# A change to a kernel

A Trainium2 kernel in Tile. Each change is traced through the code before it is run; then its result is given, and at the end why.

## The inputs

From the reference program:

~~~python
kernel_name = 'mk_conv_preact_d2_conv_nchw256_f8a961'
def setup_inputs(seed: int = 0):
    np.random.seed(seed)
    _w = jnp.asarray
    def _rec_inputs():
        import jax
        import jax.numpy as jnp
        _gk = jax.random.key(seed)
        x = -0.0002928 + 1 * jax.random.normal(jax.random.fold_in(_gk, 1), (4, 256, 64, 64), jnp.float32)
        return x
    x = _rec_inputs()
    def _L0_conv_setup():
        import jax, jax.numpy as jnp
        import numpy as np
        from jax import lax
        NUM_HEADS = 8
        HEAD_DIM = 32
        DIM = NUM_HEADS * HEAD_DIM
        SR = 2
        B, H, W = (4, 64, 64)
        key = jax.random.key(seed)
        ks = jax.random.split(key, 6)
        x = jax.random.normal(ks[0], (B, DIM, H, W), dtype=jnp.float32)
        Wq = jax.random.normal(ks[1], (DIM, DIM), dtype=jnp.float32) * (1.0 / np.sqrt(DIM))
        Wk = jax.random.normal(ks[2], (DIM, DIM, SR, SR), dtype=jnp.float32) * (1.0 / np.sqrt(DIM * SR * SR))
        Wv = jax.random.normal(ks[3], (DIM, DIM, SR, SR), dtype=jnp.float32) * (1.0 / np.sqrt(DIM * SR * SR))
        rel_h = jax.random.normal(ks[4], (1, NUM_HEADS, HEAD_DIM, 1, H // SR), dtype=jnp.float32)
        rel_w = jax.random.normal(ks[5], (1, NUM_HEADS, HEAD_DIM, W // SR, 1), dtype=jnp.float32)
        return {'x': x, 'Wq': Wq, 'Wk': Wk, 'Wv': Wv, 'rel_h': rel_h, 'rel_w': rel_w}
    _L0_conv_all = _L0_conv_setup()
    _L0_conv_in = {k: v for k, v in _L0_conv_all.items() if k in ('Wq', 'Wk', 'Wv', 'rel_h', 'rel_w', )}
    del _L0_conv_all
    def _L1_conv_setup():
        import jax, jax.numpy as jnp
        import numpy as np
        from jax import lax
        DIM = 256
        NUM_HEADS = 8
        AREA = 4
        HEAD_DIM = DIM // NUM_HEADS
        def _conv1x1(x, w, b):
            return jnp.einsum('bchw,oc->bohw', x, w) + b[None, :, None, None]
        def _dwconv7(x, w, b):
            y = lax.conv_general_dilated(x, w, window_strides=(1, 1), padding=[(3, 3), (3, 3)], dimension_numbers=('NCHW', 'OIHW', 'NCHW'), feature_group_count=x.shape[1])
            return y + b[None, :, None, None]
        key = jax.random.key(seed)
        ks = jax.random.split(key, 7)
        B, C, H, W = (4, DIM, 64, 64)
        x = jax.random.normal(ks[0], (B, C, H, W), dtype=jnp.float32)
        s = 0.02
        w_qkv = jax.random.normal(ks[1], (3 * C, C), dtype=jnp.float32) * s
        b_qkv = jnp.zeros((3 * C,), dtype=jnp.float32)
        w_pe = jax.random.normal(ks[2], (C, 1, 7, 7), dtype=jnp.float32) * s
        b_pe = jnp.zeros((C,), dtype=jnp.float32)
        w_proj = jax.random.normal(ks[3], (C, C), dtype=jnp.float32) * s
        b_proj = jnp.zeros((C,), dtype=jnp.float32)
        return {'x': x, 'w_qkv': w_qkv, 'b_qkv': b_qkv, 'w_pe': w_pe, 'b_pe': b_pe, 'w_proj': w_proj, 'b_proj': b_proj}
    _L1_conv_all = _L1_conv_setup()
    _L1_conv_in = {k: v for k, v in _L1_conv_all.items() if k in ('w_qkv', 'b_qkv', 'w_pe', 'b_pe', 'w_proj', 'b_proj', )}
    del _L1_conv_all
    return {
        "x": x,
        "L0_conv_Wq": _L0_conv_in["Wq"],
        "L0_conv_Wk": _L0_conv_in["Wk"],
        "L0_conv_Wv": _L0_conv_in["Wv"],
        "L0_conv_rel_h": _L0_conv_in["rel_h"],
        "L0_conv_rel_w": _L0_conv_in["rel_w"],
        "L1_conv_w_qkv": _L1_conv_in["w_qkv"],
        "L1_conv_b_qkv": _L1_conv_in["b_qkv"],
        "L1_conv_w_pe": _L1_conv_in["w_pe"],
        "L1_conv_b_pe": _L1_conv_in["b_pe"],
        "L1_conv_w_proj": _L1_conv_in["w_proj"],
        "L1_conv_b_proj": _L1_conv_in["b_proj"],
    }
~~~

## The kernel

This version passes the check below. Parts that the changes do not touch are left out, as marked.

~~~python
from contextlib import ExitStack
import concourse.bass as bass
import concourse.tile as tile
from concourse import mybir
from concourse.masks import make_identity
from concourse._compat import with_exitstack
FP = mybir.dt.float32
I32 = mybir.dt.int32
AF = mybir.ActivationFunctionType
ALU = mybir.AluOpType
AX = mybir.AxisListType
P = 128
B, C, HH, WW = 4, 256, 64, 64
N = HH * WW
CT = C // P
NH, HD = 8, 32
NAREA = 4
TA = N // NAREA
RA = HH // NAREA
MK = 1024
NKT = MK // P
CH = 512
NCH = N // CH
RC = CH // WW
HALO = 3
PW = WW + 2 * HALO
RP = RA + 2 * HALO
NTAP = 49
EPS = 1e-5
SCALE = HD ** -0.5
MAX_STEPS = [[0, 1], [2, 3], [4], [5], [6], [7], [], []]
LIMIT = 1e25
BLOCKS = [("A", 0), ("A", 1), ("B", 0), ("A", 2), ("B", 1), ("A", 3), ("B", 2), ("B", 3)]
UNITS = 2 * NCH
# ... lines 35 to 41 left out
    wv0: bass.AP,
    relh: bass.AP,
    relw: bass.AP,
    wqkv: bass.AP,
    bqkv: bass.AP,
    wpe: bass.AP,
    bpe: bass.AP,
    wproj: bass.AP,
    bproj: bass.AP,
    out: bass.AP,
    bad: bass.AP,
):
    nc = tc.nc
    V, S, G, T = nc.vector, nc.scalar, nc.gpsimd, nc.tensor
    const = ctx.enter_context(tc.tile_pool(name="const", bufs=1))
    pool = ctx.enter_context(tc.tile_pool(name="work", bufs=1))
    psum = ctx.enter_context(tc.tile_pool(name="psum", bufs=1, space=bass.MemoryType.PSUM))
    dram = ctx.enter_context(tc.tile_pool(name="dram", bufs=1, space=bass.MemoryType.DRAM))
# ... lines 60 to 70 stand in the diff
        xc = chunk_tile(f"{name}_{b}_{c}")
        nc.sync.dma_start(xc, xv[b][:, :, c * CH : (c + 1) * CH])
        return xc
    first = [load_chunk(0, c, "xs") for c in range(4)]
    wq0_sb = const.tile([P, CT, C], FP, name="wq0_sb")
    wk0_sb = const.tile([P, CT, 4, C], FP, name="wk0_sb")
    wv0_sb = const.tile([P, CT, 4, C], FP, name="wv0_sb")
    wqkv_sb = const.tile([P, CT, 3, C], FP, name="wqkv_sb")
    wp_sb = const.tile([P, CT, C], FP, name="wp_sb")
    S.dma_start(wk0_sb, wk0.rearrange("(t p) k o -> p t k o", p=P))
    S.dma_start(wv0_sb, wv0.rearrange("(t p) k o -> p t k o", p=P))
    S.dma_start(wq0_sb, wq0.rearrange("(t p) o -> p t o", p=P))
    relh_sb = const.tile([P, CT, 32], FP, name="relh_sb")
    relw_sb = const.tile([P, CT, 32], FP, name="relw_sb")
    S.dma_start(relh_sb, relh.rearrange("(t p) j -> p t j", p=P))
    S.dma_start(relw_sb, relw.rearrange("(t p) j -> p t j", p=P))
    G.dma_start(wqkv_sb, wqkv.rearrange("(t p) k o -> p t k o", p=P))
    G.dma_start(wp_sb, wproj.rearrange("(t p) o -> p t o", p=P))
    wpe_sb = const.tile([P, CT, NTAP], FP, name="wpe_sb")
    G.dma_start(wpe_sb, wpe.rearrange("(t p) k -> p t k", p=P))
    bqkv_sb = const.tile([P, 3, CT], FP, name="bqkv_sb")
    G.dma_start(bqkv_sb, bqkv.rearrange("k (t p) -> p k t", p=P))
    bpe_sb = const.tile([P, CT], FP, name="bpe_sb")
    G.dma_start(bpe_sb, bpe.rearrange("(t p) -> p t", p=P))
    bproj_sb = const.tile([P, CT], FP, name="bproj_sb")
    G.dma_start(bproj_sb, bproj.rearrange("(t p) -> p t", p=P))
    bpv_sb = const.tile([P, CT], FP, name="bpv_sb")
    V.tensor_add(bpv_sb, bpe_sb, bqkv_sb[:, 2, :])
    gmat = const.tile([P, P // 8, 8], FP, name="gmat")
    G.memset(gmat, 0.125)
    G.affine_select(
        out=gmat, in_=gmat, compare_op=ALU.is_ge, fill=0.0, base=0,
        pattern=[[-8, P // 8], [0, 8]], channel_multiplier=1,
    )
    G.affine_select(
        out=gmat, in_=gmat, compare_op=ALU.is_ge, fill=0.0, base=7,
# ... lines 107 to 110 left out
    G.memset(neghalf, -0.5)
    ones = const.tile([P, P], FP, name="ones")
    G.memset(ones, 1.0)
    eps = const.tile([P, 1], FP, name="eps")
    G.memset(eps, EPS)
    sums = const.tile([P, 2, len(BLOCKS) * UNITS], FP, name="sums")
    def ps_pair(name):
        return psum.tile([P, 2, CH], FP, tag="s", name=name, bufs=3)
    plan = {}
    def at(g, j, f):
        g, j = g + int(j // NKT), int(j % NKT)
        plan.setdefault((g, j), []).append(f)
    stats, norms = {}, {}
    def stats_of(key):
        if key not in stats:
            stats[key] = pool.tile([P, CT, NCH, 6], FP, tag="st", name=f"st_{key[0]}{key[1]}", bufs=3)
        return stats[key]
    def plan_norm(key, g, j):
        name = f"{key[0]}{key[1]}"
        made = {}
        def aggregate():
            for tag, cols in (("mv", 2), ("gmean", 1), ("dev", 1), ("gvar", 1), ("rstd", 1)):
                shape = [P, CT, cols] if cols > 1 else [P, CT]
                made[tag] = pool.tile(shape, FP, tag=tag, name=f"{tag}_{name}", bufs=3)
            norms[key] = made["gmean"], made["rstd"]
            mv = made["mv"]
            for t in range(CT):
                V.bn_aggr(out=mv[:, t, :], in_=stats[key][:, t].rearrange("p c s -> p (c s)"))
        def means():
            mv, mean, dev = made["mv"], made["gmean"], made["dev"]
            ps = ps_pair(f"gm_{name}")[:, 0, :CT]
            T.matmul(ps, lhsT=gmat, rhs=mv[:, :, 0], start=True, stop=True)
            S.copy(mean, ps)
            V.tensor_sub(dev, mv[:, :, 0], mean)
            V.tensor_mul(dev, dev, dev)
            V.tensor_add(dev, dev, mv[:, :, 1])
        def variances():
            ps = ps_pair(f"gv_{name}")[:, 0, :CT]
            T.matmul(ps, lhsT=gmat, rhs=made["dev"], start=True, stop=True)
            S.activation(made["gvar"], ps, AF.Identity, bias=eps)
            G.tensor_tensor(made["rstd"], made["gvar"], neghalf, ALU.pow)
        at(g, j, aggregate)
        at(g, j + 1, means)
        at(g, j + 3, variances)
    def normalize(key, dst, src, t):
        mean, rstd = norms[key]
        V.tensor_scalar(dst, src, mean[:, t : t + 1], rstd[:, t : t + 1], ALU.subtract, ALU.mult)
    qs, ks, vs, atts = {}, {}, {}, {}
    def k_tile(key):
        ks[key] = pool.tile([P, MK], FP, tag="k", name="k_" + "_".join(map(str, key)), bufs=4)
        return ks[key]
    def v_tile(key):
        vs[key] = pool.tile([P, NKT, C], FP, tag="v", name="v_" + "_".join(map(str, key)), bufs=2)
# ... lines 164 to 170 stand in the diff
            T.matmul(
                pairs[h // 2][:, h % 2, :], lhsT=k[rows, j * P : (j + 1) * P], rhs=q[rows, :],
                start=True, stop=True,
            )
# ... lines 175 to 205 stand in the diff
            nc.sync.dma_start(recs.rearrange("h (q n) -> (h q) n", n=CH // HD), few[:, 1, :])
# ... lines 207 to 215 stand in the diff
        return atts[key]
    def plan_a(b, u, prep):
        key = ("A", b)
        areas = {}
        seen = {}
        def look(c):
            seen[c] = first[c] if b == 0 and c < len(first) else load_chunk(b, c, "xs")
        def add_stats(c):
            for t in range(CT):
# ... lines 225 to 240 stand in the diff
            ps = ps_pair(f"k0ps_{b}_{a}_{qd}")[:, 0, :256]
            for n in range(8):
                t, i, w = n // 4, n // 2 % 2, n % 2
                T.matmul(
                    ps, lhsT=wk0_sb[:, t, 2 * i + w, qd * P : (qd + 1) * P],
                    rhs=taps[a][:, t, i, w], start=(n == 0), stop=(n == 7),
                )
            S.copy(ks["A", b, qd][:, a * 256 : (a + 1) * 256], ps)
        def add_position(qd):
            k = ks["A", b, qd].rearrange("p (i j) -> p i j", j=32)
            V.tensor_add(k, k, relh_sb[:, qd : qd + 1, :].to_broadcast([P, 32, 32]))
            V.tensor_add(k, k, relw_sb[:, qd, :].unsqueeze(2).to_broadcast([P, 32, 32]))
        def make_v(a, m):
            if a == 0 and m == 0:
                v_tile(key)
            ps = ps_pair(f"v0ps_{b}_{a}_{m}")[:, 0, :C]
            for n in range(8):
                t, i, w = n // 4, n // 2 % 2, n % 2
                T.matmul(
                    ps, lhsT=taps[a][:, t, i, w, m * P : (m + 1) * P],
                    rhs=wv0_sb[:, t, 2 * i + w, :], start=(n == 0), stop=(n == 7),
                )
            S.copy(vs[key][:, 2 * a + m, :], ps)
        for c in range(NCH):
            at(prep + c // 2, 4 * (c % 2), lambda c=c: look(c))
            at(prep + c // 2, 4 * (c % 2) + 3, lambda c=c: add_stats(c))
        plan_norm(key, prep + 4, 1)
        for a in range(NAREA):
            g = u - NAREA + a
            at(g - 1, 2, lambda a=a: load(a))
            at(g - 1, 5, lambda a=a: make_taps(a))
            for qd in range(2):
                at(g, 1 + 2 * qd, lambda a=a, qd=qd: make_k(a, qd))
            for m in range(2):
                at(g, 5 + 2 * m, lambda a=a, m=m: make_v(a, m))
        for qd in range(2):
# ... lines 277 to 310 stand in the diff
                lambda n=n: qs["A", b, n // 2][:, n % 2, :],
                lambda n=n: ks["A", b, n % 2],
                lambda: vs[key],
                lambda n=n: att_of(("A", b, n // 2)),
            )
            for n in range(UNITS)
        ]
    def plan_b(b, u):
        key = ("B", b)
        hs = {}
        def load(a):
            hs[a] = pool.tile([P, CT, TA], FP, tag="h", name=f"h1_{b}_{a}", bufs=3)
            for half in range(2):
                nc.sync.dma_start(hs[a][:, :, half * CH : (half + 1) * CH], xmid[b][2 * a + half])
        def norm(a):
            for t in range(CT):
                normalize(key, hs[a][:, t, :], hs[a][:, t, :], t)
        def make_k(a, qd):
            k = k_tile(("B", b, a, qd))
            ps = ps_pair(f"k1ps_{b}_{a}_{qd}")
            for half in range(2):
                for t in range(CT):
                    T.matmul(
                        ps[:, half, :], lhsT=wqkv_sb[:, t, 1, qd * P : (qd + 1) * P],
                        rhs=hs[a][:, t, half * CH : (half + 1) * CH], start=(t == 0), stop=(t == CT - 1),
                    )
            S.activation(
                k.rearrange("p (h n) -> p h n", h=2), ps, AF.Identity, bias=bqkv_sb[:, 1, qd : qd + 1]
            )
        def make_v(a, half):
            if half == 0:
                v_tile(("B", b, a))
            ps = ps_pair(f"v1ps_{b}_{a}_{half}").rearrange("p k (m c) -> p (k m) c", m=2)
            for m in range(4):
                kt = 4 * half + m
                for t in range(CT):
                    T.matmul(
                        ps[:, m, :], lhsT=hs[a][:, t, kt * P : (kt + 1) * P],
                        rhs=wqkv_sb[:, t, 2, :], start=(t == 0), stop=(t == CT - 1),
                    )
            S.copy(vs["B", b, a][:, 4 * half : 4 * half + 4, :], ps)
        def make_q(c):
            qs["B", b, c] = pool.tile([P, 2, CH], FP, tag="q", name=f"q1_{b}_{c}", bufs=2)
            ps = ps_pair(f"q1ps_{b}_{c}")
            for qd in range(2):
                for t in range(CT):
                    T.matmul(
                        ps[:, qd, :], lhsT=wqkv_sb[:, t, 0, qd * P : (qd + 1) * P],
# ... lines 359 to 361 left out
            for qd in range(2):
                S.activation(
                    qs["B", b, c][:, qd, :], ps[:, qd, :], AF.Identity, bias=bqkv_sb[:, 0, qd : qd + 1]
                )
        for a in range(NAREA):
            g = u + 4 * a
            at(g - 6, 3, lambda a=a: load(a))
            at(g - 5, 2, lambda a=a: norm(a))
            for qd in range(2):
                at(g - 4, 1 + 4 * qd, lambda a=a, qd=qd: make_k(a, qd))
            for half in range(2):
                at(g - 2 - half, 1, lambda a=a, half=half: make_v(a, 1 - half))
        for c in range(NCH):
            at(u + 2 * c - 1, 4, lambda c=c: make_q(c))
        rest = {}
        def load_rest(c):
            cv = chunk_tile(f"cv_{b}_{c}")
            xm = chunk_tile(f"xm_{b}_{c}")
            nc.sync.dma_start(cv, conv[b][c])
            nc.sync.dma_start(xm, xmid[b][c])
            rest[c] = cv, xm
        def add_conv(c):
            G.tensor_tensor(rest[c][0], rest[c][0], atts["B", b, c], ALU.add)
        def project(c):
            cv, xm = rest[c]
            ps = ps_pair(f"ops_{b}_{c}")
            for to in range(CT):
                for t in range(CT):
                    T.matmul(
                        ps[:, to, :], lhsT=wp_sb[:, t, to * P : (to + 1) * P], rhs=cv[:, t, :],
                        start=(t == 0), stop=(t == CT - 1),
                    )
            for to in range(CT):
                S.activation(cv[:, to, :], ps[:, to, :], AF.Identity, bias=bproj_sb[:, to : to + 1])
        def finish(c):
            cv, xm = rest.pop(c)
            V.tensor_add(xm, xm, cv)
# ... lines 399 to 408 stand in the diff
                lambda n=n: qs["B", b, n // 2][:, n % 2, :],
                lambda n=n: ks["B", b, n // 4, n % 2],
                lambda n=n: vs["B", b, n // 4],
                lambda n=n: att_of(("B", b, n // 2)),
# ... lines 413 to 491 stand in the diff
        u = i * UNITS
# ... lines 493 to 508 stand in the diff
    for g, j in sorted(k for k in plan if k[0] < 0):
        do(g, j)
    engines = mybir.EngineType
# ... lines 512 to 537 stand in the diff
    V.tensor_reduce(least, within, AX.X, ALU.min)
    ps = ps_pair("count")[0:1, 0, 0:1]
    T.matmul(ps, lhsT=least, rhs=ones[:, 0:1], start=True, stop=True)
    V.tensor_scalar(bad, ps, -1.0, float(P), ALU.mult, ALU.add)
class PairUnit:
    def __init__(self, group, qd, s):
        self.group, self.qd, self.s = group, qd, s
@with_exitstack
def general_path(
    ctx: ExitStack,
    tc: tile.TileContext,
    x: bass.AP,
    wq0: bass.AP,
    wk0: bass.AP,
    wv0: bass.AP,
    relh: bass.AP,
    relw: bass.AP,
# ... lines 555 to 561 left out
):
    nc = tc.nc
    V, S, G, T = nc.vector, nc.scalar, nc.gpsimd, nc.tensor
    const = ctx.enter_context(tc.tile_pool(name="gconst", bufs=1))
    pool = ctx.enter_context(tc.tile_pool(name="gwork", bufs=1))
    psum = ctx.enter_context(tc.tile_pool(name="gpsum", bufs=1, space=bass.MemoryType.PSUM))
    xv = x.rearrange("b (t p) n -> b p t n", p=P)
    ov = out.rearrange("b (t p) n -> b p t n", p=P)
    def load_x(b):
        tiles = []
        for a in range(NAREA):
            xt = pool.tile([P, CT, TA], FP, tag="x", name=f"x_{a}", bufs=5)
            nc.sync.dma_start(xt, xv[bass.ds(b, 1)].rearrange("o p t n -> p (o t) n")[:, :, a * TA : (a + 1) * TA])
            tiles.append(xt)
        return tiles
    wq0_sb = const.tile([P, CT, C], FP, name="wq0_sb")
    wk0_sb = const.tile([P, CT, 4, C], FP, name="wk0_sb")
    wv0_sb = const.tile([P, CT, 4, C], FP, name="wv0_sb")
    wqkv_sb = const.tile([P, CT, 3, C], FP, name="wqkv_sb")
    wp_sb = const.tile([P, CT, C], FP, name="wp_sb")
    S.dma_start(wk0_sb, wk0.rearrange("(t p) k o -> p t k o", p=P))
    S.dma_start(wv0_sb, wv0.rearrange("(t p) k o -> p t k o", p=P))
    S.dma_start(wq0_sb, wq0.rearrange("(t p) o -> p t o", p=P))
    relh_sb = const.tile([P, CT, 32], FP, name="relh_sb")
    relw_sb = const.tile([P, CT, 32], FP, name="relw_sb")
    S.dma_start(relh_sb, relh.rearrange("(t p) j -> p t j", p=P))
    S.dma_start(relw_sb, relw.rearrange("(t p) j -> p t j", p=P))
    G.dma_start(wqkv_sb, wqkv.rearrange("(t p) k o -> p t k o", p=P))
    G.dma_start(wp_sb, wproj.rearrange("(t p) o -> p t o", p=P))
    wpe_sb = const.tile([P, CT, 49], FP, name="wpe_sb")
    G.dma_start(wpe_sb, wpe.rearrange("(t p) k -> p t k", p=P))
    bqkv_sb = const.tile([P, 3, CT], FP, name="bqkv_sb")
    G.dma_start(bqkv_sb, bqkv.rearrange("k (t p) -> p k t", p=P))
    bpe_sb = const.tile([P, CT], FP, name="bpe_sb")
    G.dma_start(bpe_sb, bpe.rearrange("(t p) -> p t", p=P))
    bproj_sb = const.tile([P, CT], FP, name="bproj_sb")
    G.dma_start(bproj_sb, bproj.rearrange("(t p) -> p t", p=P))
    bv_row = const.tile([1, C], FP, name="bv_row")
    G.dma_start(bv_row, bqkv[2:3, :])
# ... lines 601 to 603 left out
    G.memset(gmat, 0.125)
    G.affine_select(
        out=gmat, in_=gmat, compare_op=ALU.is_ge, fill=0.0, base=0,
        pattern=[[-8, P // 8], [0, 8]], channel_multiplier=1,
    )
    G.affine_select(
        out=gmat, in_=gmat, compare_op=ALU.is_ge, fill=0.0, base=7,
# ... lines 611 to 614 left out
    G.memset(neghalf, -0.5)
    ones_row = const.tile([1, P], FP, name="ones_row")
    G.memset(ones_row, 1.0)
    def ps_small(name):
        return psum.tile([P, CH], FP, tag="m", name=name, bufs=1)
    def ps_wide(name):
        return psum.tile([P, 2, CH], FP, tag="s", name=name, bufs=3)
# ... lines 622 to 625 left out
    T.matmul(bv_ps[:, :C], lhsT=ones_row, rhs=bv_row, start=True, stop=True)
    V.tensor_copy(bv_bc, bv_ps[:, :C])
    def stats_tile(name):
        return pool.tile([P, CT, 2 * NAREA, 6], FP, tag="st", name=name, bufs=2)
    def add_stats(st, xt, a, half):
        for t in range(CT):
            V.bn_stats(out=st[:, t, 2 * a + half, :], in_=xt[:, t, half * CH : (half + 1) * CH])
    def group_stats(st, name):
# ... lines 634 to 637 left out
        T.matmul(mean_ps[:, :CT], lhsT=gmat, rhs=mv[:, :, 0], start=True, stop=True)
# ... lines 639 to 645 left out
        T.matmul(var_ps[:, :CT], lhsT=gmat, rhs=dev, start=True, stop=True)
# ... lines 647 to 649 left out
        G.tensor_tensor(rstd, var, neghalf, ALU.pow)
        return mean, rstd
    def normed(xtiles, mean, rstd, r0, r1, name):
        h = pool.tile([P, CT, RP * WW], FP, tag="h", name=f"h_{name}", bufs=2)
        for a in range(NAREA):
            lo, hi = max(r0, a * RA), min(r1, (a + 1) * RA)
            if lo < hi:
                for t in range(CT):
                    V.tensor_scalar(
                        h[:, t, (lo - r0) * WW : (hi - r0) * WW],
                        xtiles[a][:, t, (lo - a * RA) * WW : (hi - a * RA) * WW],
                        mean[:, t : t + 1], rstd[:, t : t + 1],
                        ALU.subtract, ALU.mult,
# ... lines 663 to 666 left out
    def k_tiles(name):
        tiles = pair_tiles("k", MK, 6, name)
        for kt in tiles:
            G.memset(kt[32:33, :], 1.0)
            G.memset(kt[96:97, :], 1.0)
        return tiles
    def v_tile(name):
        v = pool.tile([P, NKT, NH // 2, 3, HD], FP, tag="v", name=name, bufs=2)
        for kt in range(NKT):
            G.memset(v[:, kt, :, 1, :], 1.0)
        return v
    def by_head_pairs(ap):
        return ap.rearrange("p (g e d) -> p g e d", e=2, d=HD)
    def spread_heads(tiles, cols, ps, bias):
        for i in range(4):
            dst = tiles[i % 2][64 * (i // 2) : 64 * (i // 2) + 32, cols]
            rows = slice(32 * i, 32 * i + 32)
            if bias is None:
                (S.copy if i < 2 else V.tensor_copy)(dst, ps[rows, :])
            elif i < 2:
                S.activation(dst, ps[rows, :], AF.Identity, bias=bias[rows, :])
            else:
                V.tensor_scalar_add(dst, ps[rows, :], bias[rows, :])
    def project_heads(tiles, cols, w, h, hcols, bias, name, wide=False):
        ps = ps_any(name, wide)
        for t in range(CT):
            T.matmul(ps, lhsT=w[:, t, :], rhs=h[:, t, hcols], start=(t == 0), stop=(t == CT - 1))
        spread_heads(tiles, cols, ps, bias)
    def max_item(u, n):
        qt, half = n // 2, n % 2
# ... lines 697 to 699 left out
        for i in range(2):
            T.matmul(
# ... lines 702 to 709 left out
        V.tensor_reduce(u.nm, u.mx, AX.X, ALU.max, negate=True)
    def max_rows(u):
        ps = ps_small("nm_rows")
        for i in range(2):
            r = 32 + 64 * i
            for qt in range(4):
                T.matmul(
# ... lines 717 to 720 left out
    def probs(u, kt):
        s = ps_wide("s_exp")
        for i in range(2):
            rows = slice(64 * i, 64 * i + 33)
# ... lines 725 to 729 left out
        S.activation(p, s, AF.Exp, scale=SCALE)
        return p
    def weighted(u, av, kt, p):
        for i in range(2):
            T.matmul(
                av[64 * i : 64 * i + 64, :], lhsT=u.v[:, kt, 2 * u.qd + i, u.s : u.s + 2, :],
                rhs=p[:, i, :], start=(kt == 0), stop=(kt == NKT - 1),
            )
    def divide(u, av):
        rc = pool.tile([P, CH], FP, tag="rc", name="rc", bufs=2)
        for i in range(2):
            o = slice(64 * i + 32 * u.s, 64 * i + 32 * u.s + 32)
            d = slice(64 * i + 32 - 32 * u.s, 64 * i + 64 - 32 * u.s)
            V.reciprocal(rc[o, :], av[d, :])
            row = 32 * (u.s + 2 * i)
            V.tensor_mul(u.att[row : row + 32, u.qd, :], av[o, :], rc[o, :])
    def attend(groups, side):
        units = [PairUnit(g, g % 2, s) for g in range(len(groups)) for s in range(2)]
# ... lines 748 to 755 left out
        for ui, u in enumerate(units):
            nx = units[ui + 1] if ui + 1 < len(units) else None
            u.v, u.att = u.v_of(), u.att_of()
            av = psum.tile([P, CH], FP, tag="av", name="av", bufs=1)
            todo = side.get(ui, [])
            done = 0
            before = None
            for j in range(NKT):
# ... lines 764 to 775 left out
                before = p
# ... lines 777 to 784 left out
    def layer0(b, xs):
# ... lines 786 to 792 left out
        for a in range(NAREA):
            h = pool.tile([P, CT, RP * WW], FP, tag="h", name=f"h_0kv_{a}", bufs=2)
            taps = h[:, :, :TA].rearrange("p t (u w n) -> p t u w n", u=2, w=2)
            pixels = xs[a].rearrange("p t (i u j w) -> p t u w i j", u=2, w=2, j=32)
# ... lines 797 to 802 left out
            for qd in range(2):
# ... lines 804 to 813 left out
                for i in range(4):
                    rows = slice(32 * i, 32 * i + 32)
                    dst = ks[qd][i % 2][64 * (i // 2) : 64 * (i // 2) + 32, a * 256 : (a + 1) * 256]
# ... lines 817 to 844 left out
        def add_residual(c):
            a, half = c // 2, c % 2
            xc = xs[a][:, :, half * CH : (half + 1) * CH]
            G.tensor_tensor(xc, xc, atts[c], ALU.add)
        def finish(c):
            add_stats(st1, xs[c // 2], c // 2, c % 2)
# ... lines 851 to 868 left out
    def layer1(b, xs, st):
# ... lines 870 to 885 left out
        def make_k(a, qd, half, wide=False):
# ... lines 887 to 908 left out
        def make_pad(a, t):
            r0, r1 = rows_of(a)
            pad = pool.tile([P, RP, PW], FP, tag=f"pad{t}", name=f"pad_{a}_{t}", bufs=1)
            pads[a, t] = pad
            G.memset(pad, 0.0)
            for lo in range(r0, r1, 8):
                hi = min(lo + 8, r1)
# ... lines 916 to 923 left out
                at = lo - (a * RA - HALO)
# ... lines 925 to 929 left out
        def tap(a, n):
            dy, dx = n // 7, n % 7
            if n == 0:
                for t in range(CT):
                    accs[a, t] = pool.tile([P, TA], FP, tag=f"acc{t}", name=f"acc_{a}_{t}", bufs=1)
            src = [pads[a, t][:, dy : dy + RA, dx : dx + WW] for t in range(CT)]
            acc = [accs[a, t].rearrange("p (r w) -> p r w", w=WW) for t in range(CT)]
            w = [wpe_sb[:, t, n : n + 1] for t in range(CT)]
            if n == 0:
                V.tensor_scalar(acc[0], src[0], w[0], bpe_sb[:, 0:1], ALU.mult, ALU.add)
                S.activation(acc[1], src[1], AF.Identity, bias=bpe_sb[:, 1:2], scale=w[1])
                return
            V.scalar_tensor_tensor(acc[0], src[0], w[0], acc[0], ALU.mult, ALU.add)
            tmp = pool.tile([P, TA], FP, tag="tmp", name="tmp", bufs=2)
            S.activation(tmp.rearrange("p (r w) -> p r w", w=WW), src[1], AF.Copy, scale=w[1])
            G.tensor_tensor(accs[a, 1], accs[a, 1], tmp, ALU.add)
# ... lines 946 to 949 left out
        def finish(a, half):
            cols = slice(half * CH, (half + 1) * CH)
            for t in range(CT):
                acc = accs[a, t][:, cols]
                G.tensor_tensor(acc, acc, atts[2 * a + half][:, t, :], ALU.add)
            o = att_tile(f"o_{a}_{half}")
            for to in range(CT):
                ps = ps_small(f"ops_{a}_{half}_{to}")
                for t in range(CT):
                    T.matmul(
                        ps, lhsT=wp_sb[:, t, to * P : (to + 1) * P], rhs=accs[a, t][:, cols],
                        start=(t == 0), stop=(t == CT - 1),
                    )
                V.scalar_tensor_tensor(
                    o[:, to, :], ps, bproj_sb[:, to : to + 1], xs[a][:, to, cols], ALU.add, ALU.add
                )
            nc.sync.dma_start(
                ov[bass.ds(b, 1)].rearrange("o p t n -> p (o t) n")[:, :, a * TA + half * CH : a * TA + (half + 1) * CH], o
            )
# ... lines 969 to 997 left out
        for half in range(2):
# ... lines 999 to 1003 left out
        for half in range(2):
# ... lines 1005 to 1008 left out
def two_attention_layers(tc: tile.TileContext, *args: bass.AP):
    nc = tc.nc
    with tc.tile_pool(name="verdict", bufs=1) as pool:
# ... lines 1012 to 1021 left out
):
# ... lines 1023 to 1041 left out
    args = [
        nc.dram_tensor(f"in_{k}", v.shape, mybir.dt.from_np(v.dtype), kind="ExternalInput").ap()
        for k, v in given.items()
    ]
    args.append(nc.dram_tensor("out_0", (B, C, N), FP, kind="ExternalOutput").ap())
# ... lines 1047 to 1050 left out
~~~

## The check

Each version is built for the chip and then run in the instruction-level simulator with its race detector on. The run must end, and the outputs must be finite and agree with the reference within bounds. A version can fail by a data race, a semaphore race, a deadlock, NaN or inf, wrong values, a read of memory that it has not written, or a refusal by the build. The simulator fills memory that was never written with NaN and refuses most reads of bytes that still belong to an earlier tile. Tile gives a tile its slot at its first write; tiles of one tag take their slots in the order in which the code first writes them, while other ready work may be reordered; a deadlock over slots is found when the kernel is built.

## Change 1, to the kernel above

~~~diff
--- before.py
+++ after.py
@@ -60,11 +60,8 @@
     xv = x.rearrange("b (t p) n -> b p t n", p=P)
     ov = out.rearrange("b (t p) n -> b p t n", p=P)
     xmid = [[dram.tile([P, CT, CH], FP, name=f"xmid_{b}_{c}") for c in range(NCH)] for b in range(B)]
+    vals = [[dram.tile([P, CT, CH], FP, name=f"vals_{b}_{c}") for c in range(NCH)] for b in range(B)]
     conv = [[dram.tile([P, CT, CH], FP, name=f"conv_{b}_{c}") for c in range(NCH)] for b in range(B)]
-    def load_area(b, a):
-        xa = pool.tile([P, CT, TA], FP, tag="xa", name=f"xa_{b}_{a}", bufs=1)
-        nc.sync.dma_start(xa, xv[b][:, :, a * TA : (a + 1) * TA])
-        return xa
     def chunk_tile(name):
         return pool.tile([P, CT, CH], FP, tag="chunk", name=name, bufs=7)
     def load_chunk(b, c, name):
@@ -164,7 +161,7 @@
         return vs[key]
     def scores(unit, j):
         q, k = unit[1](), unit[2]()
-        p = [pool.tile([P, 2, CH], FP, tag="p", name="p", bufs=5) for _ in range(2)]
+        p = [pool.tile([P, 2, CH], FP, tag="p", name="p", bufs=10) for _ in range(2)]
         pairs = [ps_pair("s"), ps_pair("s")]
         for h in range(4):
             rows = slice(HD * h, HD * h + HD)
@@ -175,31 +172,34 @@
         for i in range(2):
             S.activation(p[i], pairs[i], AF.Exp, scale=SCALE)
         return p
-    def weighted(unit, j, p, sums_ps):
-        av, den = sums_ps
+    def weighted(unit, j, p, av):
         v = unit[3]()
         for h in range(4):
             T.matmul(
                 av[HD * h : HD * h + HD, :], lhsT=v[:, j, unit[0] * P + HD * h : unit[0] * P + HD * h + HD],
                 rhs=p[h // 2][:, h % 2, :], start=(j == 0), stop=(j == NKT - 1),
             )
+    def add_up(p, q):
+        G.dma_start(p[0], q[0], accum_op=ALU.add)
+        V.tensor_add(p[1], p[1], q[1])
+    dens, avs = {}, {}
+    def divisors(g, n, p):
+        if n == 0:
+            dens[g] = psum.tile([P, CH], FP, tag="den", name="den", bufs=1)
         for h in range(4):
             T.matmul(
-                den[HD * h : HD * h + HD, :], lhsT=ones[:, :HD],
-                rhs=p[h // 2][:, h % 2, :], start=(j == 0), stop=(j == NKT - 1),
-            )
-    def divide(g, unit, sums_ps):
-        av, den = sums_ps
-        av_sb = pool.tile([P, CH], FP, tag="av", name="av_sb", bufs=2)
+                dens[g][HD * h : HD * h + HD, :], lhsT=ones[:, :HD],
+                rhs=p[h // 2][:, h % 2, :], start=(n == 0), stop=(n == NKT // 2 - 1),
+            )
+    def divide(g, unit):
         den_sb = pool.tile([P, CH], FP, tag="den", name="den_sb", bufs=1)
-        rb = pool.tile([P, CH], FP, tag="rb", name="rb", bufs=2)
+        rb = pool.tile([P, CH], FP, tag="rb", name="rb", bufs=1)
         few = pool.tile([P, 2, CH // HD], FP, tag="few", name="few", bufs=2)
-        dens = dram.tile([4, CH], FP, tag="dens", name=f"dens_{g}", bufs=4)
+        rows = dram.tile([4, CH], FP, tag="rows", name=f"rows_{g}", bufs=4)
         recs = dram.tile([4, CH], FP, tag="recs", name=f"recs_{g}", bufs=4)
-        S.copy(den_sb, den)
-        S.copy(av_sb, av)
-        nc.sync.dma_start(dens, den_sb[0:P:HD, :])
-        nc.sync.dma_start(few[:, 0, :], dens.rearrange("h (q n) -> (h q) n", n=CH // HD))
+        S.copy(den_sb, dens.pop(g))
+        nc.sync.dma_start(rows, den_sb[0:P:HD, :])
+        nc.sync.dma_start(few[:, 0, :], rows.rearrange("h (q n) -> (h q) n", n=CH // HD))
         def reciprocals():
             V.reciprocal(few[:, 1, :], few[:, 0, :])
             V.tensor_reduce(sums[:, :, g], few, AX.X, ALU.add)
@@ -207,9 +207,9 @@
             for h in range(4):
                 nc.sync.dma_start(rb[HD * h : HD * h + HD, :], recs[h : h + 1, :].to_broadcast([HD, CH]))
         def multiply():
-            V.tensor_mul(unit[4]()[:, unit[0], :], av_sb, rb)
-        at(g + 1, 3, reciprocals)
-        at(g + 1, 6, multiply)
+            V.tensor_mul(unit[4]()[:, unit[0], :], avs.pop(g), rb)
+        at(g + 1, 6, reciprocals)
+        at(g + 2, 1, multiply)
     def att_of(key):
         if key not in atts:
             atts[key] = pool.tile([P, CT, CH], FP, tag="att", name="att_" + "_".join(map(str, key)), bufs=2)
@@ -225,16 +225,19 @@
                 V.bn_stats(out=stats_of(key)[:, t, c, :], in_=seen[c][:, t, :])
         taps = {}
         def load(a):
-            areas[a] = load_area(b, a)
+            areas[a] = [load_chunk(b, 2 * a + half, "xa") for half in range(2)]
         def make_taps(a):
             h = pool.tile([P, CT, TA], FP, tag="h", name=f"taps_{b}_{a}", bufs=3)
             taps[a] = h.rearrange("p t (u w n) -> p t u w n", u=2, w=2)
-            pixels = areas[a].rearrange("p t (i u j w) -> p t u w i j", u=2, w=2, j=32)
-            for t in range(CT):
-                for i in range(2):
-                    normalize(
-                        key, taps[a][:, t, i].rearrange("p w (i j) -> p w i j", j=32), pixels[:, t, i], t
-                    )
+            for half, part in enumerate(areas.pop(a)):
+                pixels = part.rearrange("p t (i u j w) -> p t u w i j", u=2, w=2, j=32)
+                for t in range(CT):
+                    for i in range(2):
+                        normalize(
+                            key,
+                            taps[a][:, t, i, :, P * half : P * half + P].rearrange("p w (i j) -> p w i j", j=32),
+                            pixels[:, t, i], t,
+                        )
         def make_k(a, qd):
             if a == 0:
                 k_tile(("A", b, qd))
@@ -277,34 +280,38 @@
             at(u - 1, 5 + qd, lambda qd=qd: add_position(qd))
         xcs, hqs = {}, {}
         def fetch(c):
-            xcs[c] = load_chunk(b, c, "xc")
+            hqs[c] = load_chunk(b, c, "hq")
         def norm_chunk(c):
-            hqs[c] = chunk_tile(f"hq_{b}_{c}")
-            for t in range(CT):
-                normalize(key, hqs[c][:, t, :], xcs[c][:, t, :], t)
+            for t in range(CT):
+                normalize(key, hqs[c][:, t, :], hqs[c][:, t, :], t)
         def make_q(c):
+            hq = hqs.pop(c)
             qs["A", b, c] = pool.tile([P, 2, CH], FP, tag="q", name=f"q0_{b}_{c}", bufs=2)
             ps = ps_pair(f"q0ps_{b}_{c}")
             for qd in range(2):
                 for t in range(CT):
                     T.matmul(
-                        ps[:, qd, :], lhsT=wq0_sb[:, t, qd * P : (qd + 1) * P], rhs=hqs[c][:, t, :],
+                        ps[:, qd, :], lhsT=wq0_sb[:, t, qd * P : (qd + 1) * P], rhs=hq[:, t, :],
                         start=(t == 0), stop=(t == CT - 1),
                     )
             S.copy(qs["A", b, c], ps)
+        def load_residual(c):
+            xcs[c] = load_chunk(b, c, "xc")
         def add_residual(c):
             G.tensor_tensor(xcs[c], xcs[c], atts["A", b, c], ALU.add)
         def store_chunk(c):
-            for t in range(CT):
-                V.bn_stats(out=stats_of(("B", b))[:, t, c, :], in_=xcs[c][:, t, :])
-            nc.sync.dma_start(xmid[b][c], xcs[c])
+            xc = xcs.pop(c)
+            for t in range(CT):
+                V.bn_stats(out=stats_of(("B", b))[:, t, c, :], in_=xc[:, t, :])
+            nc.sync.dma_start(xmid[b][c], xc)
         for c in range(NCH):
             g = u + 2 * c
             at(g - 2, 4, lambda c=c: fetch(c))
             at(g - 1, 1, lambda c=c: norm_chunk(c))
             at(g - 1, 4, lambda c=c: make_q(c))
-            at(g + 2, 7, lambda c=c: add_residual(c))
-            at(g + 3, 2, lambda c=c: store_chunk(c))
+            at(g + 2, 2, lambda c=c: load_residual(c))
+            at(g + 3, 1, lambda c=c: add_residual(c))
+            at(g + 3, 4, lambda c=c: store_chunk(c))
         return [
             (
                 n % 2,
@@ -399,10 +406,10 @@
             nc.sync.dma_start(ov[b][:, :, c * CH : (c + 1) * CH], xm)
         for c in range(NCH):
             g = u + 2 * c
-            at(g + 2, 1, lambda c=c: load_rest(c))
-            at(g + 2, 7, lambda c=c: add_conv(c))
-            at(g + 3, 2, lambda c=c: project(c))
-            at(g + 3, 4, lambda c=c: finish(c))
+            at(g + 2, 3, lambda c=c: load_rest(c))
+            at(g + 3, 1, lambda c=c: add_conv(c))
+            at(g + 3, 5, lambda c=c: project(c))
+            at(g + 3, 7, lambda c=c: finish(c))
         return [
             (
                 n % 2,
@@ -413,79 +420,68 @@
             )
             for n in range(UNITS)
         ]
-    halos = {}
-    def plan_conv(b, a, start, pace):
-        key = ("B", b)
-        r0 = 0 if a == 0 else a * RA + HALO
-        r1 = min(HH, (a + 1) * RA + HALO)
-        top = a * RA - HALO
-        hc = []
+    def plan_values(b, c, start):
+        made = {}
         def load():
-            hc.append(pool.tile([P, CT, (RA + HALO) * WW], FP, tag="hc", name=f"hc_{b}_{a}", bufs=1))
-            for c in range(r0 // RC, (r1 - 1) // RC + 1):
-                lo, hi = max(r0, c * RC), min(r1, (c + 1) * RC)
+            made["h"] = chunk_tile(f"hv_{b}_{c}")
+            nc.sync.dma_start(made["h"], xmid[b][c])
+        def norm():
+            for t in range(CT):
+                normalize(("B", b), made["h"][:, t, :], made["h"][:, t, :], t)
+        def values():
+            h = made.pop("h")
+            ps = ps_pair(f"vals_ps_{b}_{c}")
+            for t in range(CT):
+                for tt in range(CT):
+                    T.matmul(
+                        ps[:, t, :], lhsT=wqkv_sb[:, tt, 2, t * P : (t + 1) * P], rhs=h[:, tt, :],
+                        start=(tt == 0), stop=(tt == CT - 1),
+                    )
+            for t in range(CT):
+                S.activation(h[:, t, :], ps[:, t, :], AF.Identity, bias=bqkv_sb[:, 2, t : t + 1])
+            nc.sync.dma_start(vals[b][c], h)
+        when = int(start * NKT)
+        at(0, when, load)
+        at(0, when + 5, norm)
+        at(0, when + 7, values)
+    def plan_conv(b, a, t, start, pace):
+        made = {}
+        top, bottom = max(0, a * RA - HALO), min(HH, (a + 1) * RA + HALO)
+        def load():
+            made["v"] = pool.tile([P, RP, WW], FP, tag="vin", name=f"vin_{b}_{a}_{t}", bufs=2)
+            for c in range(top // RC, (bottom - 1) // RC + 1):
+                lo, hi = max(top, c * RC), min(bottom, (c + 1) * RC)
                 nc.sync.dma_start(
-                    hc[0][:, :, (lo - r0) * WW : (hi - r0) * WW],
-                    xmid[b][c][:, :, (lo - c * RC) * WW : (hi - c * RC) * WW],
+                    made["v"][:, lo - top : hi - top, :],
+                    vals[b][c][:, t, (lo - c * RC) * WW : (hi - c * RC) * WW].rearrange("p (r w) -> p r w", w=WW),
                 )
-        def norm():
-            for t in range(CT):
-                part = hc[0][:, t, : (r1 - r0) * WW]
-                normalize(key, part, part, t)
-        def plan_tile(t, start):
-            made = {}
-            def clear():
-                made["pad"] = pool.tile([P, RP, PW], FP, tag="pad", name=f"pad_{b}_{a}_{t}", bufs=2)
-                G.memset(made["pad"], 0.0)
-                if a > 0:
-                    G.tensor_copy(made["pad"][:, : 2 * HALO, HALO : HALO + WW], halos[t])
-            def fill(lo, hi, last):
-                ps = ps_pair(f"pad_ps_{b}_{a}_{t}_{lo}")
-                n = 0
-                for at_ in range(lo, hi, RC):
-                    rows = min(RC, hi - at_)
-                    for tt in range(CT):
-                        T.matmul(
-                            ps[:, n, : rows * WW], lhsT=wqkv_sb[:, tt, 2, t * P : (t + 1) * P],
-                            rhs=hc[0][:, tt, (at_ - r0) * WW : (at_ - r0 + rows) * WW],
-                            start=(tt == 0), stop=(tt == CT - 1),
-                        )
-                    n += 1
-                S.activation(
-                    made["pad"][:, lo - top : hi - top, HALO : HALO + WW],
-                    ps.rearrange("p k (r w) -> p (k r) w", w=WW)[:, : hi - lo, :],
-                    AF.Identity, bias=bqkv_sb[:, 2, t : t + 1],
+        def tap(dy, dx):
+            y0, y1 = max(0, -dy - a * RA), min(RA, HH - dy - a * RA)
+            x0, x1 = max(0, -dx), min(WW, WW - dx)
+            up = a * RA + dy - top
+            src = made["v"][:, y0 + up : y1 + up, x0 + dx : x1 + dx]
+            n = (dy + HALO) * 7 + dx + HALO
+            w = wpe_sb[:, t, n : n + 1]
+            if dy == 0 and dx == 0:
+                made["acc"] = pool.tile([P, RA, WW], FP, tag="acc", name=f"acc_{b}_{a}_{t}", bufs=2)
+                V.tensor_scalar(made["acc"], src, w, bpv_sb[:, t : t + 1], ALU.mult, ALU.add)
+            else:
+                dst = made["acc"][:, y0:y1, x0:x1]
+                V.scalar_tensor_tensor(dst, src, w, dst, ALU.mult, ALU.add)
+        def store():
+            for half in range(2):
+                nc.sync.dma_start(
+                    conv[b][2 * a + half][:, t, :],
+                    made["acc"][:, half * RC : (half + 1) * RC, :].rearrange("p r w -> p (r w)"),
                 )
-                if last and a < NAREA - 1:
-                    halos[t] = pool.tile([P, 2 * HALO, WW], FP, tag=f"halo{t}", name=f"halo_{b}_{a}_{t}", bufs=1)
-                    G.tensor_copy(halos[t], made["pad"][:, RA:, HALO : HALO + WW])
-            def tap(n):
-                dy, dx = n // 7, n % 7
-                src = made["pad"][:, dy : dy + RA, dx : dx + WW]
-                w = wpe_sb[:, t, n : n + 1]
-                if n == 0:
-                    made["acc"] = pool.tile([P, TA], FP, tag="acc", name=f"acc_{b}_{a}_{t}", bufs=2)
-                    made["rows"] = made["acc"].rearrange("p (r w) -> p r w", w=WW)
-                    V.tensor_scalar(made["rows"], src, w, bpv_sb[:, t : t + 1], ALU.mult, ALU.add)
-                else:
-                    V.scalar_tensor_tensor(made["rows"], src, w, made["rows"], ALU.mult, ALU.add)
-            def store():
-                for half in range(2):
-                    nc.sync.dma_start(
-                        conv[b][2 * a + half][:, t, :], made["acc"][:, half * CH : (half + 1) * CH]
-                    )
-            when = lambda units: ((start + units) * NKT) // 1
-            at(0, when(-1.0), clear)
-            parts = [(lo, min(lo + 2 * RC, r1)) for lo in range(r0, r1, 2 * RC)]
-            for n, (lo, hi) in enumerate(parts):
-                at(0, when(-0.7 + 0.3 * n), lambda lo=lo, hi=hi: fill(lo, hi, hi == r1))
-            for n in range(NTAP):
-                at(0, when(pace * n / NTAP), lambda n=n: tap(n))
-            at(0, when(pace), store)
-        at(0, ((start - 1.6) * NKT) // 1, load)
-        at(0, ((start - 1.2) * NKT) // 1, norm)
-        for t in range(CT):
-            plan_tile(t, start + t * pace)
+        when = lambda units: int((start + units) * NKT)
+        at(0, when(-0.9), load)
+        taps = [(0, 0)] + [
+            (dy, dx) for dy in range(-HALO, HALO + 1) for dx in range(-HALO, HALO + 1) if dy or dx
+        ]
+        for n, (dy, dx) in enumerate(taps):
+            at(0, when(pace * n / NTAP), lambda dy=dy, dx=dx: tap(dy, dx))
+        at(0, when(pace), store)
     units = []
     ends = {}
     for i, (layer, b) in enumerate(BLOCKS):
@@ -493,16 +489,19 @@
         if layer == "A":
             units += plan_a(b, u, u - UNITS)
             ends[b] = u + UNITS
-            plan_norm(("B", b), u + UNITS + 1, 3)
+            plan_norm(("B", b), u + UNITS + 1, 5)
         else:
             units += plan_b(b, u)
     pace = 3.3
     start = 0.0
     for b in range(B):
-        start = max(start, ends[b] + 3.4)
+        start = max(start, ends[b] + 4.5)
+        for c in range(NCH):
+            plan_values(b, c, start - 2.4 + max(0, c - 2) * pace)
         for a in range(NAREA):
-            plan_conv(b, a, start, pace)
-            start += CT * pace
+            for t in range(CT):
+                plan_conv(b, a, t, start, pace)
+                start += pace
     def do(g, j):
         for f in plan.pop((g, j), []):
             f()
@@ -512,26 +511,32 @@
     ctx.enter_context(
         tc.manual_schedule(engines={engines.PE, engines.Activation, engines.DVE, engines.Pool, engines.SP})
     )
-    before = None
-    for g, unit in enumerate(units):
-        for j in range(NKT):
-            p = scores(unit, j)
-            if j > 0:
-                do(g, j)
-            if before is not None:
-                weighted(*before)
-                if j == 0:
-                    divide(g - 1, units[g - 1], before[3])
-                    do(g, j)
-            elif j == 0:
-                do(g, j)
+    before, later = None, {}
+    last = len(units) * NKT
+    step = 0
+    while step < last or plan or later:
+        g, j = divmod(step, NKT)
+        if step < last:
+            p = scores(units[g], j)
+        do(g, j)
+        if before is not None:
+            weighted(*before)
             if j == 0:
-                both = [psum.tile([P, CH], FP, tag=name, name=name, bufs=1) for name in ("av", "den")]
-            before = (unit, j, p, both)
-    weighted(*before)
-    divide(len(units) - 1, units[-1], before[3])
-    while plan:
-        do(*min(plan))
+                avs[g - 1] = pool.tile([P, CH], FP, tag="av", name="av_sb", bufs=2)
+                S.copy(avs[g - 1], before[3])
+        if step < last:
+            if j == 0:
+                av = psum.tile([P, CH], FP, tag="av", name="av", bufs=1)
+            if j % 2:
+                add_up(before[2], p)
+                later[step + 3] = g, j // 2, before[2]
+        before = (units[g], j, p, av) if step < last else None
+        if step in later:
+            g, n, p = later.pop(step)
+            divisors(g, n, p)
+            if n == NKT // 2 - 1:
+                divide(g, units[g])
+        step += 1
     within = pool.tile([P, 2 * len(units)], FP, tag="within", name="within", bufs=1)
     V.tensor_scalar(within, sums.rearrange("p k g -> p (k g)"), LIMIT, None, ALU.is_le)
     least = pool.tile([P, 1], FP, tag="least", name="least", bufs=1)
~~~

### Trace

1. The diff, in order.
- DRAM: `vals` tiles added; `load_area` and its tag `xa` (8192 B) go.
- `scores`: tag `p` goes from 5 to 10 buffers. `weighted` writes only `av`.
- `add_up` (accumulating DMA on GpSimd, add on VectorE), `divisors` (PSUM `den`), `divide` (DRAM tag `rows`, `rb` 2 to 1); `multiply` at (g+2, 1), `reciprocals` at (g+1, 6).
- `plan_a`: areas as two `chunk` tiles, `hq` normalized in place, `load_residual` (g+2, 2), `add_residual` (g+3, 1), `store_chunk` (g+3, 4).
- `plan_b`: `load_rest` (g+2, 3), `add_conv` (g+3, 1), `project` (g+3, 5), `finish` (g+3, 7).
- `plan_values` and a new `plan_conv` with tags `vin` and `acc`; `hc`, `pad`, `halo0/1` go.
- Starts move: `ends[b] + 4.5`, one `plan_conv` per t. The main loop runs by `step`, with `later`.

2. Space per partition. Added: `p` 5 x 4096 = 20480 and `vin` 2 x 22 x 64 x 4 = 11264, together 31744. Removed: `xa` 8192, `rb` 2048, `hc` 9728, `pad` 2 x 6160 = 12320, halos 3072, together 35360. The net is 3616 B less. PSUM: `s` holds 3 x 2 banks, `av` 1, `den` 1, which is 8. Both fit.

3. Does the `p` ring survive the late reader? For odd step s, `add_up(before[2], p)` changes the tiles of step s-1 after `weighted(*before)` has read them. `later[step + 3]` makes `divisors` read them at s+3. Those tiles hold their slots until that read, so their reuse comes at s+4 at the earliest, after it in program order, and at most eight of the ten slots are held at once. No slot cycle.

4. Is the accumulating DMA legal? `G.dma_start(p[0], q[0], accum_op=ALU.add)` is issued from GpSimd. The Trainium skill's DMA page ties per-element accumulate to SWDGE, which is this queue, and warns that other accesses to the same bytes must wait on semaphores. Both operands are declared SBUF tiles, which Tile tracks: the exp write and the matmul read come before, the `divisors` read after. Closed.

5. PSUM `den`: n = 0 at step 8g+4, n = 3 at 8g+10, where `divide` copies it out. The next group opens at 8g+12. Start and stop match four contributions. `avs[g]` is made at 8g+8 and read at 8g+17, and `avs[g+2]` is made at 8g+24, so two buffers suffice. The single `rb` is filled at (g+1, 6) and read at (g+2, 1), before the next fill at (g+2, 6).

6. Does anything run the attention output's consumer too early? The queue is `plan.setdefault((g, j), []).append(f)` and `for f in plan.pop((g, j), []): f()`, so callbacks of one key run in append order.
- Block A, b = 0, u = 0, c = 0: `at(g + 3, 1, ... add_residual(c))` is appended to key (3, 1) during planning, before the main loop.
- Unit 1 fills the t = 1 half, since `unit[0]` is n % 2 = 1 and `att_of` uses n // 2 = 0. Its `divisors` with n = 3 run at step 8 + 10 = 18 = (2, 2). There `divide(1, ...)` calls `at(g + 2, 1, multiply)`, key (3, 1) again, appended now.
- At step 25 the list therefore has `add_residual(0)` ahead of unit 1's `multiply`.

7. What does `add_residual(0)` read? `G.tensor_tensor(xcs[c], xcs[c], atts["A", b, c], ALU.add)` takes the whole [P, CT, CH] tile. Unit 0's `multiply` at (2, 1) created `att_A_0_0` and wrote only `[:, 0, :]`. The other writer of `[:, 1, :]` is the `multiply` that stands later in the same list. Can dependency tracking repair that? It follows traced order, so the later write becomes a write after the read, ordered behind it. The `[:, 1, :]` bytes are unwritten at that read, on every schedule. The old keys were (2, 6) for that multiply and (2, 7) for the residual, so the tie is new.

8. The same tie in the other layer: `add_conv` sits at (g+3, 1) from planning, and unit g+1's multiply is appended there later. It recurs for every chunk of every block.

9. Values before taps, b = 0, start 20.5. Chunks 0 to 2 load at 18.1 (step 144) and store at 151; `vin` for a = 0 loads at 19.6 (156) and needs rows 0..18. For a = 1 it needs chunk 4, stored near 25.6, and loads at 26.2. For a = 2 chunk 6 is stored near 32.2 and the load is at 32.8. For a = 3 chunk 7 is stored near 35.5, the load at 39.4. `norms["B", 0]` completes at (18, 0) and the norm runs at (18, 5). These orders hold.

10. Tap bounds: for a = 0, dy = -3, `y0` = 3, `top` = 0, `up` = -3, source rows 0..12. For a = 3, dy = 3, `top` = 45, `y1` = 13, `up` = 6, source rows 6..18, and `vin` is filled for 19 rows. Columns clip the same way. Tap (0, 0) comes first and writes all of `acc`. No out-of-bounds access here.

11. Is `conv` ready for `load_rest`? Block B, b = 0 has u = 32. `load_rest(6)` is at (46, 3) = step 371 and reads both halves of `conv[0][6]`. The a = 3, t = 1 tile starts at 20.5 + 7 x 3.3 = 43.6, and its store is at int(46.9 x 8) = 375. The load precedes the store by four steps, so `[:, 1, :]` is unwritten there too. Formerly the store stood at 366 and the load at 369. For b = 3 the steps are 1015 and 1011, the same fault.

12. Can `chunk` with seven slots deadlock first? The heaviest moment found is (44, 4): three `hv` tiles for b = 1 (46.9 - 2.4 = 44.5), `cv` and `xm` from (44, 3), and two area tiles from (44, 2). That is seven. At (45, 2) the next two area tiles meet three `hv`, `cv` and `xm`: seven again, since the former areas ended at (44, 5). `hq` arrives only at (46, 4), after the `hv` tiles and that pair ended. Exactly full, no cycle.

13. Loop end: the last divisors fall at step 1026, where `divide` appends to keys (128, 6) and (129, 1), both ahead of the counter, and the planned keys end at (129, 7). It ends.

14. Ranking. The build has room and no slot cycle was found. The first fault met is step 25's read of the unwritten half of `att_A_0_0`, certain by list order; the `conv` read at step 371 is a second certain one. NaN in the output would only follow from these. The forecast is a failure by a read of memory never written.

Verdict before the run: it reads memory that it has not written, or goes out of bounds (chance of passing: 3 in 100).

### Result

The version read memory that it had not written, or went out of bounds.

~~~text
RuntimeError: Attempt to read data for sbuf tensor att_A_0_0_825 (id: 104) accessed memory that's partially uninitialized
~~~

## Trying a fix

Step 7 found this fault: the message's `att_A_0_0` lacks its `[:, 1, :]` half when `add_residual(0)` reads it. Both late consumers need a key after `multiply`. Step 8's `add_conv` tie and step 11's early `conv` reads, 371 before 375 and 1011 before 1015, need mending too.

~~~diff
--- before.py
+++ after.py
@@ -311,5 +311,5 @@
             at(g - 1, 4, lambda c=c: make_q(c))
             at(g + 2, 2, lambda c=c: load_residual(c))
-            at(g + 3, 1, lambda c=c: add_residual(c))
+            at(g + 3, 2, lambda c=c: add_residual(c))
             at(g + 3, 4, lambda c=c: store_chunk(c))
         return [
@@ -407,6 +407,6 @@
         for c in range(NCH):
             g = u + 2 * c
-            at(g + 2, 3, lambda c=c: load_rest(c))
-            at(g + 3, 1, lambda c=c: add_conv(c))
+            at(g + 3, 0, lambda c=c: load_rest(c))
+            at(g + 3, 2, lambda c=c: add_conv(c))
             at(g + 3, 5, lambda c=c: project(c))
             at(g + 3, 7, lambda c=c: finish(c))
~~~

Both consumers now run one key after the second `multiply`, and still before `store_chunk` at 4 and `project` at 5. The last `conv` stores at 375 and 1015 precede `load_rest` at 376 and 1016, by one step only. `cv` and `xm` are taken later and released at the same key, so `chunk` stays within seven, full at (45, 2). Space is unchanged. The residual risk is a fault that the first read hid, such as a race around the accumulating DMA. Chance of passing: 85 in 100.

The patched version passed the check.

The run passed. It confirms the patched schedule as a whole, not each hunk alone, and the patched version was not run on a chip. The patch cures both faults by order. It gives up part of the prefetch: `load_rest` now stands two steps ahead of `add_conv` instead of six, for every chunk, though only chunk 6 of b = 0 and of b = 3 was early. An earlier start for `plan_conv` would be another place.

## Why change 1 failed

The rule that decides the case comes from the code: `at` appends to a list per key and `do` runs that list in order, so a callback planned up front precedes one that `divide` appends later. Tile keeps a read ahead of a write that is traced after it. Before the change the multiply stood at `at(g + 1, 6, multiply)` and its reader one key later, at `at(g + 2, 7, ...)`.

A chip would be harmed too (not run). The add would take stale SBUF bytes into `xmid`.

The trace in hindsight. Steps 6 and 7 decided it and hold. Step 11's second fault recounts correctly, but no run shows it: the first fault stopped the simulator, and the patched version has both mended. There the two loads stand at 376 and 1016, behind the stores at 375 and 1015.

The failing run settles that the build completes, so the space and slot doubts of steps 2 and 12 did not stop it. The patched version's pass shows that the accumulating DMA of step 4 draws no complaint from the race detector.

To carry over. When callbacks are moved in a schedule keyed by (unit, step), list both the key and the moment of appending. A consumer queued during planning runs ahead of a producer appended to the same key at run time. Recompute fractional store times against every load of the bytes stored as well.
